# A change to a kernel

A Trainium2 kernel in raw Bass. Each change is traced through the code before it is run; then its result is given, and at the end why.

## The inputs

From the reference program:

~~~python
kernel_name = 'mk_rec_standalone_d1_rec_r8_24cf80'
~~~

The reference program's inputs, by name, type and shape:

~~~text
r_target_item: int32 [256, 2]
r_hist_item: int32 [256, 200, 2]
r_neg_hist_item: int32 [256, 200, 2]
r_hist_valid_lens: int32 [256]
r_sparse_feature: int32 [256, 8]
L0_rec_dense_feature: float32 [256, 16]
L0_rec_emb: float32 [12500, 32]
L0_rec_gru_wih: float32 [192, 64]
L0_rec_gru_whh: float32 [192, 64]
L0_rec_gru_bih: float32 [192]
L0_rec_gru_bhh: float32 [192]
L0_rec_augru_wih: float32 [192, 64]
L0_rec_augru_whh: float32 [192, 64]
L0_rec_augru_bih: float32 [192]
L0_rec_augru_bhh: float32 [192]
L0_rec_att_w1: float32 [256, 64]
L0_rec_att_b1: float32 [64]
L0_rec_att_w2: float32 [64, 16]
L0_rec_att_b2: float32 [16]
L0_rec_att_w3: float32 [16, 1]
L0_rec_att_b3: float32 [1]
L0_rec_bn_gamma: float32 [336]
L0_rec_bn_beta: float32 [336]
L0_rec_dnn_w1: float32 [336, 256]
L0_rec_dnn_b1: float32 [256]
L0_rec_dnn_w2: float32 [256, 128]
L0_rec_dnn_b2: float32 [128]
L0_rec_out_w: float32 [128, 1]
L0_rec_out_b: float32 [1]
~~~

## The kernel

This version passes the check below. Parts that the changes do not touch are left out, as marked.

~~~python
from contextlib import ExitStack
import concourse.bass as bass
from concourse import mybir
F32 = mybir.dt.float32
BF16 = mybir.dt.bfloat16
I32 = mybir.dt.int32
U32 = mybir.dt.uint32
ALU = mybir.AluOpType
ACT = mybir.ActivationFunctionType
AX = mybir.AxisListType
B, T, E, V = 256, 200, 32, 12500
D = 2 * E
HALF = D
P = 128
NSP = 8
ND = 16
HID1, HID2 = 256, 128
ATT1, ATT2 = 64, 16
BN_EPS = 1e-5
MASKED = 1e9
UN = 8
BODIES = T // UN
SLOTS = 2 * T + UN
MISC = 2 + NSP + 1
IDX = 2 * T
R_, Z_, N_ = 0, 1, 2
GRU, AUG = 0, 1
def build_dien(nc, lens_row, lens_col, ints, dense, emb, gate_w, gate_b, att_w1, att_b1, att_w2, att_b2,
               att_w3, att_b3, bn_par, w1, b1, w2, b2, out_w, out_b, out):
    ctx = ExitStack()
    with ctx:
        def sb(name, shape, dt=F32):
            return ctx.enter_context(nc.sbuf_tensor(name, shape, dt))
        def bank(name):
            return ctx.enter_context(nc.psum_tensor(name, [P, 512], F32))
        def sem(name):
            return ctx.enter_context(nc.semaphore(name))
        slot_x = sb("slot_x", [P, SLOTS, D])
        hist_a = sb("hist_a", [P, UN + 1 + T + 2, D])
        fetched = sb("fetched", [P, UN, D])
        slot_idx = sb("slot_idx", [P, 2 * T, 2], U32)
        stage_idx = sb("stage_idx", [P, UN, 2], U32)
        misc_idx = sb("misc_idx", [P, 2, 2 + NSP], U32)
        spare = [(UN + 1 + 3) * D]
        def early(shape, dt=F32, rows_=P):
            n = 1
            for k in shape:
                n *= k
            words = n if dt != BF16 else n // 2
            flat = hist_a[:, :, :].rearrange("p k d -> p (k d)")[0:rows_, spare[0]:spare[0] + words]
            spare[0] += words
            assert spare[0] <= (UN + 1 + T) * D
            flat = flat if dt == F32 else flat.bitcast(dt)
            return flat if len(shape) == 1 else flat.rearrange("p (a b) -> p a b", a=shape[0])
# ... lines 55 to 67 left out
        iota_p = sb("iota_p", [P, 1])
# ... lines 69 to 72 left out
        ends = sb("ends", [P, 2])
        ends_i = sb("ends_i", [1, 2], I32)
        ends_f = sb("ends_f", [1, 2])
        gate_open = sb("gate_open", [P, 1])
        table_call = sb("table_call", [P, 1])
        ident = sb("ident", [P, P])
        ones_b = sb("ones_b", [P, P], BF16)
        gw = sb("gw", [P, 12, P])
        minus_r = sb("minus_r", [P, P])
# ... lines 82 to 105 left out
        att_bc = sb("att_bc", [P, 2 * UN, 2 * D])
        r_t = sb("r_t", [P, 2 * D])
        z_t = sb("z_t", [P, 2 * D])
        az_t = sb("az_t", [P, 2 * D])
        m_t = sb("m_t", [P, 2 * D])
        n_t = sb("n_t", [P, 2 * D])
        v_t = sb("v_t", [P, 2 * D])
        keep_t = sb("keep_t", [P, 2 * D])
        state = sb("state", [P, 2, 2 * D])
# ... lines 115 to 135 left out
        bank_r = [bank(f"bank_r{q}") for q in range(2)]
        bank_z = [bank(f"bank_z{q}") for q in range(2)]
        bank_n = [bank(f"bank_n{q}") for q in range(2)]
# ... lines 139 to 141 left out
        att_dram = nc.dram_tensor("att_dram", [2, 2, 2 * T + UN, D], F32, kind="Internal").ap()
# ... lines 143 to 153 left out
        s_stage = sem("s_stage")
        s_pair = [sem(f"s_pair{p}") for p in range(4)]
        s_target = sem("s_target")
        s_sparse = sem("s_sparse")
        s_turned = sem("s_turned")
        s_filed = sem("s_filed")
# ... lines 160 to 166 left out
        s_zero_b = sem("s_zero_b")
# ... lines 168 to 181 left out
        s_pd = [sem(f"s_pd{c}") for c in range(2)]
        s_bc = sem("s_bc")
        s_bc_both = sem("s_bc_both")
        s_stored = sem("s_stored")
        s_spt = sem("s_spt")
        s_feat = sem("s_feat")
        s_dt = sem("s_dt")
# ... lines 189 to 212 left out
                self.keep_ok = sem(f"{name}_keep_ok")
                self.v_ok = sem(f"{name}_v_ok")
        alone = Steps("alone")
        beside = Steps("beside")
        both = Steps("both")
        def cols(tile, pair, off=0, u=0):
            if not pair:
                return tile[:, off + u % 2 * D:off + (u % 2 + 1) * D]
            four = tile[:, off:off + 4 * D].rearrange("p (k d) -> p k d", d=D)
            return four[:, 0:4:3, :] if u % 2 == 0 else four[:, 1:3, :]
        def own(tile, pair):
            return tile[:, :].rearrange("p (c d) -> p c d", d=D) if pair else tile[:, 0:D]
        def blocks(tile, first, n):
            flat = tile[:, :, :].rearrange("p k d -> p (k d)")
            return flat[:, bass.ds(limited(first * D, 0, flat.shape[1] - n * D), n * D)]
        def b_slot(top, u):
            return top - 1 - u
        def pair_of_states(c, base, u):
            return blocks(hist_a, base + (UN + 1 + u), 2) if c == 0 else blocks(slot_x, b_slot(base, u + 1), 2)
        def pair_of_inputs(c, base, u):
            return blocks(slot_x, base + u, 2) if c == 0 else blocks(slot_x, b_slot(base, u + 1), 2)
        def bounds(eng):
            eng.wait_ge(s_bounds, 1)
            slots = eng.value_load(ends_i[0:1, 0:1], min_val=T + UN, max_val=2 * T)
            steps = eng.value_load(ends_i[0:1, 1:2], min_val=1, max_val=T)
            n_slots = eng.snap((slots + (UN - 1)) >> 3)
            n_b = eng.snap((steps + (UN - 1)) >> 3)
            return n_slots, n_b
        def limited(value, low, high):
            return value if isinstance(value, int) else value.with_bounds(min_val=low, max_val=high)
        block = ctx.enter_context(nc.Block())
        @block.sync
        def _(sp):
# ... lines 246 to 271 left out
            def save_att(c):
                flat = att_dram[c, :, 0:T, :]
                sp.wait_ge(s_ptc[c], 1)
                n = 0
                for k in range(4):
                    row, left = k * P, min(P, 2 * T - k * P)
                    while left:
                        s, t0 = row // T, row % T
                        m = min(left, T - t0)
                        at = row - k * P
                        sp.dma_start(flat[s, t0:t0 + m, :], prob_t[at:at + m, k, :]).then_inc(s_pd[c], 16)
                        row, left, n = row + m, left - m, n + 1
                sp.wait_ge(s_pd[c], 16 * n)
            def load_att(c, first, at, landed):
                for s in range(2):
                    src = att_dram[c, s, bass.ds(first, UN), :].rearrange("(a t) d -> a t d", a=1)
                    sp.dma_start(att_bc[s * D:(s + 1) * D, bass.ds(at, UN), c * D:(c + 1) * D],
                                 src.to_broadcast([D, UN, D])).then_inc(landed, 16)
# ... lines 290 to 293 left out
            with sp.Fori(0, n_b) as i:
                first = held(sp, "first", (i + 1) * UN, UN, T + UN)
                at = held(sp, "at", ((i + 1) & 1) * UN, 0, UN)
                sp.wait_ge(beside.az_ok, i * UN + 1)
                sp.wait_ge(s_bc, i * 32 + 32)
                load_att(0, first, at, s_bc)
            save_att(1)
            first = held(sp, "first_a", n_b * UN, UN, T)
            sp.wait_ge(beside.az_ok, n_b * UN)
            sp.wait_ge(s_bc, n_b * 32 + 32)
            load_att(0, first, 0, s_bc_both)
            load_att(1, 0, 0, s_bc_both)
# ... lines 306 to 318 left out
        def _(pool):
# ... lines 320 to 333 left out
            def gather(dst, idx):
                return nc.gpsimd.indirect_dma_start(
                    out=dst, out_offset=None, in_=emb[:, :],
                    in_offset=bass.IndirectOffsetOnAxis(ap=idx, axis=0))
            flat_idx = slot_idx[:, :, :].rearrange("p k f -> p (k f)")
            def fetch_half(i, k, first):
                if not first:
                    pool.wait_ge(s_pair[2 * k], i * 64)
                    pool.wait_ge(s_pair[2 * k + 1], i * 64)
                nc.gpsimd.tensor_copy(stage_idx[:, :, :].rearrange("p k f -> p (k f)")[:, k * UN:(k + 1) * UN],
                                      flat_idx[:, bass.ds(i * (2 * UN) + k * UN, UN)]).then_inc(s_stage, 1)
                pool.wait_ge(s_stage, i * 2 + (k + 1))
                if not first:
                    pool.wait_ge(s_turned, i * 2 + (k - 1))
                nc.gpsimd.tensor_tensor(gate_open[:, :], iota_p[:, :], iota_p[:, :], ALU.add)
                for q in range(4):
                    for f in range(2):
                        slot = 4 * k + q
                        gather(fetched[:, slot, f * E:(f + 1) * E],
                               stage_idx[:, slot, f:f + 1]).then_inc(s_pair[slot // 2], 16)
            pool.wait_ge(s_table, 1)
            fetch_half(0, 0, True)
            fetch_half(0, 1, True)
            for c in range(2):
                for f in range(2):
                    gather(target[:, c, f * E:(f + 1) * E], misc_idx[:, c, f:f + 1]).then_inc(s_target, 16)
            n_slots, n_b = bounds(pool)
            with pool.Fori(1, n_slots) as i:
                i = pool.snap(limited(i, 1, 2 * BODIES - 1))
                fetch_half(i, 0, False)
                fetch_half(i, 1, False)
            with pool.Fori(0, n_b) as i:
                base = pool.snap(i * UN)
                top = pool.snap(limited(n_slots * UN - base, UN, 2 * T))
                for u in range(UN):
                    pool.wait_ge(beside.state_ok, base + (u + 2))
                    nc.gpsimd.tensor_copy(blocks(slot_x, b_slot(top, u), 1),
                                          state[:, (u + 1) % 2, D:2 * D]).then_inc(s_stored, 1)
            for c in range(2):
                for f in range(NSP):
                    gather(sparse[:, c, f * E:(f + 1) * E], misc_idx[:, c, 2 + f:3 + f]).then_inc(s_sparse, 16)
        @block.tensor
        def _(pe):
# ... lines 377 to 396 left out
            def turn(m, k, q):
                pe.wait_ge(s_pair[2 * k + q], m * 64 + 64)
                if q == 0 and not (isinstance(m, int) and m == 0):
                    pe.wait_ge(s_filed, m * 8 + (4 * k - 3))
                pair = fetched[:, 4 * k + 2 * q:4 * k + 2 * q + 2, :].rearrange("p k d -> p (k d)")
                done = nc.tensor.transpose(turn_bank[k][:, P * q:P * (q + 1)], pair, ident[:, :])
                if q == 1:
                    done.then_inc(s_turned, 1)
            def seed(to, off, c, bias, w, x):
                at = off + c * P
                mm(to[:, at:at + P], bias_w[:, bias, :], ones_b[:, :], start=at == 0, stop=w is None,
                   skip_group_check=True)
                if w is not None:
                    mm(to[:, at:at + P], gw[:, w, :], x, start=False, stop=True, skip_group_check=True)
            def seed_rz(q, kind, c, x):
                seed(bank_r[q], 0, c, 4 * kind + R_, 6 * kind + R_, x)
                seed(bank_z[q], 0, c, 4 * kind + Z_, 6 * kind + Z_, x)
            def seed_n(q, kind, c, x):
                seed(bank_n[q], 0, c, 4 * kind + 2, 6 * kind + N_, x)
                seed(bank_n[q], 4 * D, c, 4 * kind + 3, None, None)
            def add_state(to, off, c, u, w, h):
                if c is None:
                    dst = cols(to, True, off, u)
                else:
                    at = off + c * P + (u % 2 if c == 0 else 1 - u % 2) * D
                    dst = to[:, at:at + D]
                return mm(dst, w, h, start=False, stop=True, skip_group_check=True)
            def att_layer1(c, base, p, n1):
                pe.wait_ge(s_qh[c], n1)
                pe.wait_ge(s_a1[c], n1)
                to = bank_1[:, 0:P]
                mm(to, aw1[:, 1, :], pair_of_states(c, base, 2 * p), start=True, stop=False)
                mm(to, aw1[:, 3, :], qh[:, p % 2, :, :], start=False, stop=True).then_inc(s_l1[c], 1)
            def att_layer2(c, p, n1, body1):
                pe.wait_ge(s_a1[c], n1 + 1)
                if p == 0:
                    pe.wait_ge(s_sc[c], body1)
                mm(bank_2[:, 0:P], aw2[:, p, :], att1[:, :], start=p == 0, stop=p == 3,
                   skip_group_check=True).then_inc(s_l2[c], 1)
            def att_layer3(c, body1):
                pe.wait_ge(s_a2[c], body1)
                mm(bank_2[:, P:P + 8], att2[:, :], aw3[:, :], start=True, stop=True,
                   skip_group_check=True).then_inc(s_l3[c], 1)
            def att_extras(c, base, i, u):
                if u % 2 == 0:
                    att_layer1(c, base, u // 2, i * 4 + (u // 2 + 1))
                else:
                    att_layer2(c, u // 2, i * 4 + (u // 2 + 1), i + 1)
                if u == UN - 1:
                    att_layer3(c, i + 1)
# ... lines 447 to 466 left out
            def phase1(i, turning):
                base = pe.snap(i * UN) if not isinstance(i, int) else i * UN
                for u in range(UN):
                    q, t1 = u // 2 % 2, base + (u + 1)
                    pe.wait_ge(alone.state_ok, t1)
                    h = blocks(hist_a, base + (UN + u), 1)
                    add_state(bank_r[0], 0, 0, u, gw[:, 3 + R_, :], h).then_inc(alone.r_mm, 1)
                    add_state(bank_n[q], 4 * D, 0, u, gw[:, 3 + N_, :], h).then_inc(alone.n_mm, 1)
                    add_state(bank_z[0], 0, 0, u, gw[:, 3 + Z_, :], h).then_inc(alone.z_mm, 1)
                    if turning and u % 2:
                        turn(i + 1, u // 4, u // 2 % 2)
                    att_extras(0, base - UN, i, u)
# ... lines 479 to 500 left out
            def att_turn(c):
                pe.wait_ge(s_prob[c], 1)
                flat = prob[:, :, :].rearrange("p s t -> p (s t)")
                for k in range(4):
                    n = min(P, 2 * T - k * P)
                    last = nc.tensor.transpose(bank_2[0:n, k * D:(k + 1) * D], flat[:, k * P:k * P + n],
                                               ident[0:D, 0:D])
                last.then_inc(s_pt[c], 1)
# ... lines 509 to 511 left out
               skip_group_check=True).then_inc(s_l3[1], 1)
            pe.wait_ge(alone.state_ok, T + 1)
            pe.wait_ge(s_filed, n_slots * 8 + 1)
            def seed_chain(q, kind, c, x):
                seed_rz(q, kind, c, x)
                seed_n(q, kind, c, x)
            first_top = limited(n_slots * UN, T + UN, 2 * T)
            seed_chain(0, AUG, 0, pair_of_states(0, 0, 0))
            seed_chain(0, GRU, 1, pair_of_inputs(1, first_top, 0))
            pe.wait_ge(s_zero_b, 1)
            with pe.Fori(0, n_b) as i:
                base = pe.snap(i * UN)
                top = pe.snap(limited(n_slots * UN - base, UN, 2 * T))
                for u in range(UN):
                    q = u // 2 % 2
                    pe.wait_ge(beside.state_ok, base + (u + 1))
                    for to, off, g, done in ((bank_r, 0, R_, beside.r_mm), (bank_n, 4 * D, N_, beside.n_mm),
                                             (bank_z, 0, Z_, beside.z_mm)):
                        add_state(to[q], off, 0, u, gw[:, 6 + 3 + g, :], state[:, u % 2, 0:D])
                        add_state(to[q], off, 1, u, gw[:, 3 + g, :], state[:, u % 2, D:2 * D]).then_inc(done, 1)
                    if u % 2 == 0:
                        seed_chain(1 - q, AUG, 0, pair_of_states(0, base, u + 2))
                    else:
                        seed_chain(1 - q, GRU, 1, pair_of_inputs(1, top, u + 1))
                    if u == 0:
                        pe.wait_ge(s_stored, base + 2)
                    att_extras(1, top + UN, i, u)
            top = pe.snap(limited(n_slots * UN - n_b * UN, 0, 2 * T))
            pe.wait_ge(s_stored, n_b * UN + 2)
            for u in range(UN):
                att_extras(1, top + UN, n_b, u)
            done = pe.snap(limited(n_b * UN, UN, T))
            first = pe.snap(sp_min(pe, "first_pair", done, T - UN))
            pe.wait_ge(beside.n_ok, n_b * UN)
            seed_chain(0, AUG, 0, pair_of_states(0, first, 0))
            seed_chain(0, AUG, 1, pair_of_inputs(1, first_top, 0))
            att_turn(1)
            n_rest = pe.snap(sp_max(pe, BODIES - n_b, n_b))
            with pe.Fori(0, n_rest) as i:
# ... lines 551 to 553 left out
                for u in range(UN):
                    q, t1 = u // 2 % 2, begun + (u + 1)
                    pe.wait_ge(both.keep_ok, t1)
                    add_state(bank_r[q], 0, None, u, minus_r[:, :], keep_t[:, :])
                    pe.wait_ge(both.v_ok, t1)
                    add_state(bank_r[q], 0, None, u, gw[:, 9 + R_, :], v_t[:, :]).then_inc(both.r_mm, 1)
                    pe.wait_ge(both.state_ok, t1)
                    h = state[:, u % 2, :]
                    add_state(bank_n[q], 4 * D, None, u, gw[:, 9 + N_, :], h).then_inc(both.n_mm, 1)
                    add_state(bank_z[q], 0, None, u, gw[:, 9 + Z_, :], h).then_inc(both.z_mm, 1)
                    if u % 2 == 0:
                        seed_chain(1 - q, AUG, 0, pair_of_states(0, base, u + 2))
                    else:
                        seed_chain(1 - q, AUG, 1, pair_of_inputs(1, top, u + 1))
            pe.wait_ge(s_sparse, 16 * 2 * NSP)
            pe.wait_ge(s_ptc[1], 1)
            for c in range(2):
# ... lines 571 to 593 left out
        def _(act):
            A = nc.scalar.activation
            def file_piece(m, k, n):
                e, s = n // 2, n % 2
                if n == 0:
                    act.wait_ge(s_turned, m * 2 + (k + 1))
                src = turn_bank[k][e * D:(e + 1) * D, 0:2 * P].rearrange("p (q c) -> p q c", q=2)[:, :, s * D:(s + 1) * D]
                dst = slot_x[s * D:(s + 1) * D, bass.ds(m * UN + (4 * k + e), 2, step=2), :]
                A(dst, src, ACT.Copy).then_inc(s_filed, 1)
            def sig_r(s, bank_, u, pair, t1):
                act.wait_ge(s.r_mm, t1)
                A(own(r_t, pair), cols(bank_, pair, 0, u), ACT.Sigmoid).then_inc(s.r_ok, 1)
            def sig_z(s, bank_, u, pair, t1):
                act.wait_ge(s.z_mm, t1)
                A(own(z_t, pair), cols(bank_, pair, 0, u), ACT.Sigmoid).then_inc(s.z_ok, 1)
            def tanh(s, bank_, u, pair, t1):
                act.wait_ge(s.pre_ok, t1)
                A(own(n_t, pair), cols(bank_, pair, 0, u), ACT.Tanh).then_inc(s.n_ok, 1)
            def att_relu1(c, i, p):
                n1 = i * 4 + (p + 1)
                act.wait_ge(s_l1q[c], n1)
                act.wait_ge(s_l2[c], n1)
                A(att1[:, :], bank_1[:, 0:P], ACT.Relu).then_inc(s_a1[c], 1)
            def att_relu2(c, i):
                act.wait_ge(s_l2[c], i * 4 + 5)
                A(att2[:, :], bank_2[:, 0:P], ACT.Relu, bias=ab2[:, :]).then_inc(s_a2[c], 1)
            def load_gate_functions():
                A(table_call[:, :], iota_p[:, :], ACT.Sigmoid)
# ... lines 622 to 666 left out
            def exps(c):
                act.wait_ge(s_max[c], 1)
                for s in range(2):
                    last = A(prob[:, s, :], score[c][:, s, 2 * UN:], ACT.Exp, bias=smx[:, s:s + 1],
                             accum_out=ssum[:, s:s + 1])
                last.then_inc(s_exp[c], 1)
                load_gate_functions()
            exps(0)
            with act.Fori(0, n_b) as i:
                base = act.snap(i * UN)
                for u in range(UN):
                    q, t1 = u // 2 % 2, base + (u + 1)
                    sig_r(beside, bank_r[q], u, True, t1)
                    if u % 2:
                        att_relu1(1, i, u // 2)
                    sig_z(beside, bank_z[q], u, True, t1)
                    tanh(beside, bank_n[q], u, True, t1)
                    if u == UN - 1:
                        att_relu2(1, i)
            for p in range(4):
# ... lines 687 to 705 left out
        def _(dve):
            v = nc.vector
            count = [0]
            def link(ins):
                count[0] += 1
                ins.then_inc(s_dve, 1)
                dve.wait_ge(s_dve, count[0])
# ... lines 713 to 756 left out
                                     from_b[:, 0:T, f], ALU.subtract))
                link(v.tensor_tensor(rows[:, f, 0:T], rows[:, f, 0:T], keep_a, ALU.mult))
                link(v.tensor_tensor(slot_idx[:, 0:T, f], rows[:, f, 0:T], from_b[:, 0:T, f], ALU.add))
            v.tensor_copy(slot_idx[:, T:, :].rearrange("p k f -> p (k f)"),
                          from_b[:, T:, :].rearrange("p k f -> p (k f)")).then_inc(s_table, 1)
            dve.wait_ge(s_weights, 128)
            v.memset(bias_w[:, :, :].rearrange("p g c -> p (g c)").bitcast(F32), 0.0)
# ... lines 764 to 790 left out
            v.memset(feat[2][0:D, :], 0.0)
            v.memset(mv[:, :, :], 0.0)
            v.memset(state[:, 0, :], 0.0)
            v.memset(att_bc[:, :, D:2 * D], 1.0)
            first_counts = [s_filed, s_stored, s_stored, alone.state_ok, beside.state_ok]
            for c in range(2):
                first_counts += [s_qh[c], s_a1[c], s_l2[c]]
            for k, free in enumerate(first_counts):
# ... lines 799 to 804 left out
            def sums(s, bank_, u, pair, t1):
                dve.wait_ge(s.r_ok, t1)
                dve.wait_ge(s.n_mm, t1)
                v.tensor_tensor(own(m_t, pair), cols(bank_, pair, 4 * D, u), own(r_t, pair),
                                ALU.mult).then_inc(s.mul_ok, 1)
                dve.wait_ge(s.mul_ok, t1)
                v.tensor_tensor(cols(bank_, pair, 0, u), own(m_t, pair), cols(bank_, pair, 0, u),
                                ALU.add).then_inc(s.pre_ok, 1)
            def kept(s, n, w, before, t1):
                return v.scalar_tensor_tensor(keep_t[:, 0:n], w[:, 0:n], -1.0, before, ALU.add,
                                              ALU.mult).then_inc(s.keep_ok, 1)
            def new_state(s, n, w, after, t1, lead):
                dve.wait_ge(s.n_ok, t1)
                v.tensor_tensor(v_t[:, 0:n], w[:, 0:n], n_t[:, 0:n], ALU.mult).then_inc(s.v_ok, 1)
                dve.wait_ge(s.v_ok, t1 + lead)
                dve.wait_ge(s.keep_ok, t1 + lead)
                v.tensor_tensor(after, v_t[:, 0:n], keep_t[:, 0:n], ALU.subtract).then_inc(s.state_ok, 1)
            def pair_step(s, u, flip, t1, lead):
                sums(s, bank_n[u // 2 % 2], u, True, t1)
                dve.wait_ge(s.z_ok, t1)
                a = blocks(att_bc, flip * (UN * 2) + 2 * u, 2)
                v.tensor_tensor(az_t[:, :], z_t[:, :], a, ALU.mult).then_inc(s.az_ok, 1)
                dve.wait_ge(s.az_ok, t1)
                kept(s, 2 * D, az_t, state[:, u % 2, :], t1)
                if s is beside:
                    dve.wait_ge(s_stored, t1)
                new_state(s, 2 * D, az_t, state[:, (u + 1) % 2, :], t1, lead)
            def att_query(c, base, p):
                twice = query[c][:, :].rearrange("p (o d) -> p o d", o=1).to_broadcast([P, 2, D])
                v.tensor_tensor(qh[:, p % 2, :, :], twice,
                                pair_of_states(c, base, 2 * p).rearrange("p (o d) -> p o d", o=2),
                                ALU.mult).then_inc(s_qh[c], 1)
            def file_scores(c, i):
                dve.wait_ge(s_l3[c], i + 1)
                src = bank_2[:, P:P + 8].rearrange("p (g s) -> p s g", s=2)
                for e in range(2):
                    at = e if c == 0 else 1 - e
                    to = limited(i * UN + at, 0, UN + T + at)
                    last = v.tensor_copy(score[c][:, :, bass.ds(to, 4, step=2)], src[e * D:(e + 1) * D])
                last.then_inc(s_sc[c], 1)
            def att_add_query(c, i, p):
                twice = hq[c][:, :].rearrange("p (o d) -> p o d", o=1).to_broadcast([P, 2, D])
                to = bank_1[:, 0:P].rearrange("p (o d) -> p o d", o=2)
                dve.wait_ge(s_l1[c], i * 4 + (p + 1))
                v.tensor_tensor(to, to, twice, ALU.add).then_inc(s_l1q[c], 1)
            def att_extras(c, base, i, u):
                back, here = base
                if u % 2 == 0:
                    att_add_query(c, i, u // 2)
                if u == 1:
                    file_scores(c, i)
                if u % 2 and u < UN - 1:
                    att_query(c, back, (u + 1) // 2)
                if u == UN - 1 and here is not None:
                    att_query(c, here, 0)
            def phase1(i):
                base = dve.snap(i * UN) if not isinstance(i, int) else i * UN
                for u in range(UN):
                    t1 = base + (u + 1)
                    sums(alone, bank_n[u // 2 % 2], u, False, t1)
                    dve.wait_ge(alone.z_ok, t1)
                    kept(alone, D, z_t, blocks(hist_a, base + (UN + u), 1), t1)
                    new_state(alone, D, z_t, blocks(hist_a, base + (UN + 1 + u), 1), t1, 0)
                    if u == UN - 1:
                        dve.wait_ge(alone.state_ok, base + 3)
                    att_extras(0, (base - UN, base), i, u)
# ... lines 871 to 899 left out
            with dve.Fori(0, n_b) as i:
                base = dve.snap(i * UN)
                top = dve.snap(limited(n_slots * UN - base, UN, 2 * T))
                flip = dve.snap(i & 1)
                dve.wait_ge(s_bc, i * 32 + 32)
                for u in range(UN):
                    pair_step(beside, u, flip, base + (u + 1), 0)
                    if u == UN - 1:
                        dve.wait_ge(s_stored, base + 4)
                    att_extras(1, (top + UN, top), i, u)
            top = dve.snap(limited(n_slots * UN - n_b * UN, 0, 2 * T))
            for u in range(UN):
                att_extras(1, (top + UN, None), n_b, u)
            file_scores(1, n_b + 1)
            dve.wait_ge(s_stored, n_b * UN + 2)
            dve.wait_ge(beside.state_ok, n_b * UN + 1)
            link(v.memset(state[:, 0, D:2 * D], 0.0))
            v.tensor_copy(v_t[:, :], state[:, 0, :]).then_inc(both.v_ok, 1)
            v.memset(keep_t[:, :], 0.0).then_inc(both.keep_ok, 1)
# ... lines 919 to 921 left out
            with dve.Fori(0, n_rest) as i:
                begun = dve.snap(i * UN)
                flip = dve.snap(i & 1)
                dve.wait_ge(s_bc_both, i * 64 + 64)
                for u in range(UN):
                    pair_step(both, u, flip, begun + (u + 1), 1)
            dve.wait_ge(s_spt, 1)
            dve.wait_ge(both.state_ok, n_rest * UN + 1)
            for c in range(2):
# ... lines 931 to 953 left out
def held(eng, name, value, low, high):
    out = eng.alloc_register(name)
    eng.reg_mov(out, eng.to_reg(value))
    return bass.RuntimeValue.of_register_unchecked(out, min_val=low, max_val=high)
def sp_max(eng, a, b):
    out = eng.alloc_register("larger")
    eng.reg_alu(out, eng.to_reg(a), eng.to_reg(b), ALU.max)
    return bass.RuntimeValue.of_register_unchecked(out, min_val=BODIES // 2, max_val=BODIES)
def sp_min(eng, name, a, b):
    out = eng.alloc_register(name)
    eng.reg_alu(out, eng.to_reg(a), b, ALU.min)
    return bass.RuntimeValue.of_register_unchecked(out, min_val=0, max_val=b)
def _twice(w):
    import numpy as np
    n, m = w.shape
    o = np.zeros((2 * n, 2 * m), w.dtype)
    o[:n, :m] = w
    o[n:, m:] = w
    return o
def kernel(**inputs):
# ... lines 974 to 1024 left out
    aps = [nc.dram_tensor(k, a.shape, mybir.dt.from_np(a.dtype), kind="ExternalInput").ap()
           for k, a in arrays.items()]
    out = nc.dram_tensor("out", (1, B), F32, kind="ExternalOutput").ap()
# ... lines 1028 to 1031 left out
~~~

## The check

Each version is built for the chip and then run in the instruction-level simulator with its race detector on. The run must end, and the outputs must be finite and agree with the reference within bounds. A version can fail by a data race, a semaphore race, a deadlock, NaN or inf, wrong values, a read of memory that it has not written, or a refusal by the build. The simulator fills memory that was never written with NaN and refuses most reads of bytes that still belong to an earlier tile.

## Change 1, to the kernel above

~~~diff
--- before.py
+++ after.py
@@ -38,7 +38,7 @@
         slot_x = sb("slot_x", [P, SLOTS, D])
         hist_a = sb("hist_a", [P, UN + 1 + T + 2, D])
         fetched = sb("fetched", [P, UN, D])
-        slot_idx = sb("slot_idx", [P, 2 * T, 2], U32)
+        slot_idx = sb("slot_idx", [P, 2 * T + 2, 2], U32)
         stage_idx = sb("stage_idx", [P, UN, 2], U32)
         misc_idx = sb("misc_idx", [P, 2, 2 + NSP], U32)
         spare = [(UN + 1 + 3) * D]
@@ -73,7 +73,6 @@
         ends = sb("ends", [P, 2])
         ends_i = sb("ends_i", [1, 2], I32)
         ends_f = sb("ends_f", [1, 2])
-        gate_open = sb("gate_open", [P, 1])
         table_call = sb("table_call", [P, 1])
         ident = sb("ident", [P, P])
         ones_b = sb("ones_b", [P, P], BF16)
@@ -182,7 +181,6 @@
         s_pd = [sem(f"s_pd{c}") for c in range(2)]
         s_bc = sem("s_bc")
         s_bc_both = sem("s_bc_both")
-        s_stored = sem("s_stored")
         s_spt = sem("s_spt")
         s_feat = sem("s_feat")
         s_dt = sem("s_dt")
@@ -213,13 +211,17 @@
                 self.keep_ok = sem(f"{name}_keep_ok")
                 self.v_ok = sem(f"{name}_v_ok")
         alone = Steps("alone")
-        beside = Steps("beside")
+        aug_a = Steps("aug_a")
+        gru_b = Steps("gru_b")
         both = Steps("both")
         def cols(tile, pair, off=0, u=0):
             if not pair:
                 return tile[:, off + u % 2 * D:off + (u % 2 + 1) * D]
             four = tile[:, off:off + 4 * D].rearrange("p (k d) -> p k d", d=D)
             return four[:, 0:4:3, :] if u % 2 == 0 else four[:, 1:3, :]
+        def chain_cols(c, off, u):
+            at = off + (u % 2 if c == 0 else 1 - u % 2) * D
+            return slice(at, at + D)
         def own(tile, pair):
             return tile[:, :].rearrange("p (c d) -> p c d", d=D) if pair else tile[:, 0:D]
         def blocks(tile, first, n):
@@ -294,12 +296,12 @@
             with sp.Fori(0, n_b) as i:
                 first = held(sp, "first", (i + 1) * UN, UN, T + UN)
                 at = held(sp, "at", ((i + 1) & 1) * UN, 0, UN)
-                sp.wait_ge(beside.az_ok, i * UN + 1)
+                sp.wait_ge(aug_a.az_ok, i * UN + 1)
                 sp.wait_ge(s_bc, i * 32 + 32)
                 load_att(0, first, at, s_bc)
             save_att(1)
             first = held(sp, "first_a", n_b * UN, UN, T)
-            sp.wait_ge(beside.az_ok, n_b * UN)
+            sp.wait_ge(aug_a.az_ok, n_b * UN)
             sp.wait_ge(s_bc, n_b * 32 + 32)
             load_att(0, first, 0, s_bc_both)
             load_att(1, 0, 0, s_bc_both)
@@ -336,39 +338,35 @@
                     out=dst, out_offset=None, in_=emb[:, :],
                     in_offset=bass.IndirectOffsetOnAxis(ap=idx, axis=0))
             flat_idx = slot_idx[:, :, :].rearrange("p k f -> p (k f)")
-            def fetch_half(i, k, first):
+            staged = stage_idx[:, :, :].rearrange("p k f -> p (k f)")
+            def stage(i, p):
+                nc.gpsimd.tensor_copy(staged[:, 4 * p:4 * p + 4],
+                                      flat_idx[:, bass.ds(i * (2 * UN) + 4 * p, 4)]).then_inc(s_stage, 1)
+            def fetch_pair(i, p, first):
+                nxt, j = (p + 1) % 4, i + (p + 1) // 4
                 if not first:
-                    pool.wait_ge(s_pair[2 * k], i * 64)
-                    pool.wait_ge(s_pair[2 * k + 1], i * 64)
-                nc.gpsimd.tensor_copy(stage_idx[:, :, :].rearrange("p k f -> p (k f)")[:, k * UN:(k + 1) * UN],
-                                      flat_idx[:, bass.ds(i * (2 * UN) + k * UN, UN)]).then_inc(s_stage, 1)
-                pool.wait_ge(s_stage, i * 2 + (k + 1))
-                if not first:
-                    pool.wait_ge(s_turned, i * 2 + (k - 1))
-                nc.gpsimd.tensor_tensor(gate_open[:, :], iota_p[:, :], iota_p[:, :], ALU.add)
-                for q in range(4):
+                    pool.wait_ge(s_turned, i * 4 + (p - 3))
+                if not first or p == 3:
+                    pool.wait_ge(s_pair[nxt], j * 64)
+                pool.wait_ge(s_stage, i * 4 + (p + 1))
+                stage(j, nxt)
+                for slot in (2 * p, 2 * p + 1):
                     for f in range(2):
-                        slot = 4 * k + q
                         gather(fetched[:, slot, f * E:(f + 1) * E],
-                               stage_idx[:, slot, f:f + 1]).then_inc(s_pair[slot // 2], 16)
+                               stage_idx[:, slot, f:f + 1]).then_inc(s_pair[p], 16)
             pool.wait_ge(s_table, 1)
-            fetch_half(0, 0, True)
-            fetch_half(0, 1, True)
+            stage(0, 0)
+            for p in range(4):
+                fetch_pair(0, p, True)
             for c in range(2):
                 for f in range(2):
                     gather(target[:, c, f * E:(f + 1) * E], misc_idx[:, c, f:f + 1]).then_inc(s_target, 16)
             n_slots, n_b = bounds(pool)
             with pool.Fori(1, n_slots) as i:
                 i = pool.snap(limited(i, 1, 2 * BODIES - 1))
-                fetch_half(i, 0, False)
-                fetch_half(i, 1, False)
-            with pool.Fori(0, n_b) as i:
-                base = pool.snap(i * UN)
-                top = pool.snap(limited(n_slots * UN - base, UN, 2 * T))
-                for u in range(UN):
-                    pool.wait_ge(beside.state_ok, base + (u + 2))
-                    nc.gpsimd.tensor_copy(blocks(slot_x, b_slot(top, u), 1),
-                                          state[:, (u + 1) % 2, D:2 * D]).then_inc(s_stored, 1)
+                for p in range(4):
+                    fetch_pair(i, p, False)
+            pool.wait_ge(s_stage, n_slots * 4 + 1)
             for c in range(2):
                 for f in range(NSP):
                     gather(sparse[:, c, f * E:(f + 1) * E], misc_idx[:, c, 2 + f:3 + f]).then_inc(s_sparse, 16)
@@ -400,26 +398,22 @@
                     pe.wait_ge(s_filed, m * 8 + (4 * k - 3))
                 pair = fetched[:, 4 * k + 2 * q:4 * k + 2 * q + 2, :].rearrange("p k d -> p (k d)")
                 done = nc.tensor.transpose(turn_bank[k][:, P * q:P * (q + 1)], pair, ident[:, :])
-                if q == 1:
-                    done.then_inc(s_turned, 1)
-            def seed(to, off, c, bias, w, x):
-                at = off + c * P
+                done.then_inc(s_turned, 1)
+            def seed(to, at, bias, w, x):
                 mm(to[:, at:at + P], bias_w[:, bias, :], ones_b[:, :], start=at == 0, stop=w is None,
                    skip_group_check=True)
                 if w is not None:
                     mm(to[:, at:at + P], gw[:, w, :], x, start=False, stop=True, skip_group_check=True)
-            def seed_rz(q, kind, c, x):
-                seed(bank_r[q], 0, c, 4 * kind + R_, 6 * kind + R_, x)
-                seed(bank_z[q], 0, c, 4 * kind + Z_, 6 * kind + Z_, x)
-            def seed_n(q, kind, c, x):
-                seed(bank_n[q], 0, c, 4 * kind + 2, 6 * kind + N_, x)
-                seed(bank_n[q], 4 * D, c, 4 * kind + 3, None, None)
-            def add_state(to, off, c, u, w, h):
-                if c is None:
-                    dst = cols(to, True, off, u)
-                else:
-                    at = off + c * P + (u % 2 if c == 0 else 1 - u % 2) * D
-                    dst = to[:, at:at + D]
+            def seed_rz(q, kind, at, x):
+                seed(bank_r[q], at, 4 * kind + R_, 6 * kind + R_, x)
+                seed(bank_z[q], at, 4 * kind + Z_, 6 * kind + Z_, x)
+            def seed_n(q, kind, at, x):
+                seed(bank_n[q], at, 4 * kind + 2, 6 * kind + N_, x)
+                seed(bank_n[q], 4 * D + at, 4 * kind + 3, None, None)
+            def seed_all(q, kind, at, x):
+                seed_rz(q, kind, at, x)
+                seed_n(q, kind, at, x)
+            def add_state(dst, w, h):
                 return mm(dst, w, h, start=False, stop=True, skip_group_check=True)
             def att_layer1(c, base, p, n1):
                 pe.wait_ge(s_qh[c], n1)
@@ -470,9 +464,9 @@
                     q, t1 = u // 2 % 2, base + (u + 1)
                     pe.wait_ge(alone.state_ok, t1)
                     h = blocks(hist_a, base + (UN + u), 1)
-                    add_state(bank_r[0], 0, 0, u, gw[:, 3 + R_, :], h).then_inc(alone.r_mm, 1)
-                    add_state(bank_n[q], 4 * D, 0, u, gw[:, 3 + N_, :], h).then_inc(alone.n_mm, 1)
-                    add_state(bank_z[0], 0, 0, u, gw[:, 3 + Z_, :], h).then_inc(alone.z_mm, 1)
+                    add_state(cols(bank_r[0], False, 0, u), gw[:, 3 + R_, :], h).then_inc(alone.r_mm, 1)
+                    add_state(cols(bank_n[q], False, 4 * D, u), gw[:, 3 + N_, :], h).then_inc(alone.n_mm, 1)
+                    add_state(cols(bank_z[0], False, 0, u), gw[:, 3 + Z_, :], h).then_inc(alone.z_mm, 1)
                     if turning and u % 2:
                         turn(i + 1, u // 4, u // 2 % 2)
                     att_extras(0, base - UN, i, u)
@@ -512,39 +506,47 @@
                skip_group_check=True).then_inc(s_l3[1], 1)
             pe.wait_ge(alone.state_ok, T + 1)
             pe.wait_ge(s_filed, n_slots * 8 + 1)
-            def seed_chain(q, kind, c, x):
-                seed_rz(q, kind, c, x)
-                seed_n(q, kind, c, x)
             first_top = limited(n_slots * UN, T + UN, 2 * T)
-            seed_chain(0, AUG, 0, pair_of_states(0, 0, 0))
-            seed_chain(0, GRU, 1, pair_of_inputs(1, first_top, 0))
-            pe.wait_ge(s_zero_b, 1)
-            with pe.Fori(0, n_b) as i:
+            seed_all(0, AUG, 0, pair_of_states(0, 0, 0))
+            seed_all(1, GRU, 0, pair_of_inputs(1, first_top, 0))
+            def chain_step(s, c, kind, u, t1, h):
+                pe.wait_ge(s.state_ok, t1)
+                for to, off, g, done in ((bank_r, 0, R_, s.r_mm), (bank_n, 4 * D, N_, s.n_mm), (bank_z, 0, Z_, s.z_mm)):
+                    add_state(to[c][:, chain_cols(c, off, u)], gw[:, 6 * kind + 3 + g, :], h).then_inc(done, 1)
+            def chain_seed(s, c, kind, t1, x):
+                pe.wait_ge(s.r_ok, t1)
+                pe.wait_ge(s.z_ok, t1)
+                seed_rz(c, kind, 0, x)
+                pe.wait_ge(s.n_ok, t1)
+                seed_n(c, kind, 0, x)
+            def phase2(i, first):
                 base = pe.snap(i * UN)
                 top = pe.snap(limited(n_slots * UN - base, UN, 2 * T))
                 for u in range(UN):
-                    q = u // 2 % 2
-                    pe.wait_ge(beside.state_ok, base + (u + 1))
-                    for to, off, g, done in ((bank_r, 0, R_, beside.r_mm), (bank_n, 4 * D, N_, beside.n_mm),
-                                             (bank_z, 0, Z_, beside.z_mm)):
-                        add_state(to[q], off, 0, u, gw[:, 6 + 3 + g, :], state[:, u % 2, 0:D])
-                        add_state(to[q], off, 1, u, gw[:, 3 + g, :], state[:, u % 2, D:2 * D]).then_inc(done, 1)
-                    if u % 2 == 0:
-                        seed_chain(1 - q, AUG, 0, pair_of_states(0, base, u + 2))
+                    chain_step(aug_a, 0, AUG, u, base + (u + 1), state[:, u % 2, 0:D])
+                    if u % 2 == 0 and not (first and u == 0):
+                        chain_seed(gru_b, 1, GRU, base + u, pair_of_inputs(1, top, u))
+                    if u % 2:
+                        att_layer2(1, u // 2, i * 4 + (u // 2 + 1), i + 1)
+                    if u == UN - 1:
+                        att_layer3(1, i + 1)
+                    chain_step(gru_b, 1, GRU, u, base + (u + 1), blocks(slot_x, b_slot(top, u - 1), 1))
+                    if u % 2:
+                        chain_seed(aug_a, 0, AUG, base + (u + 1), pair_of_states(0, base, u + 1))
                     else:
-                        seed_chain(1 - q, GRU, 1, pair_of_inputs(1, top, u + 1))
-                    if u == 0:
-                        pe.wait_ge(s_stored, base + 2)
-                    att_extras(1, top + UN, i, u)
+                        att_layer1(1, top + UN, u // 2, i * 4 + (u // 2 + 1))
+            pe.wait_ge(s_zero_b, 1)
+            phase2(0, True)
+            with pe.Fori(1, n_b) as i:
+                phase2(pe.snap(limited(i, 1, BODIES - 1)), False)
             top = pe.snap(limited(n_slots * UN - n_b * UN, 0, 2 * T))
-            pe.wait_ge(s_stored, n_b * UN + 2)
+            pe.wait_ge(gru_b.state_ok, n_b * UN + 1)
             for u in range(UN):
                 att_extras(1, top + UN, n_b, u)
             done = pe.snap(limited(n_b * UN, UN, T))
             first = pe.snap(sp_min(pe, "first_pair", done, T - UN))
-            pe.wait_ge(beside.n_ok, n_b * UN)
-            seed_chain(0, AUG, 0, pair_of_states(0, first, 0))
-            seed_chain(0, AUG, 1, pair_of_inputs(1, first_top, 0))
+            seed_all(0, AUG, 0, pair_of_states(0, first, 0))
+            seed_all(0, AUG, P, pair_of_inputs(1, first_top, 0))
             att_turn(1)
             n_rest = pe.snap(sp_max(pe, BODIES - n_b, n_b))
             with pe.Fori(0, n_rest) as i:
@@ -554,17 +556,17 @@
                 for u in range(UN):
                     q, t1 = u // 2 % 2, begun + (u + 1)
                     pe.wait_ge(both.keep_ok, t1)
-                    add_state(bank_r[q], 0, None, u, minus_r[:, :], keep_t[:, :])
+                    add_state(cols(bank_r[q], True, 0, u), minus_r[:, :], keep_t[:, :])
                     pe.wait_ge(both.v_ok, t1)
-                    add_state(bank_r[q], 0, None, u, gw[:, 9 + R_, :], v_t[:, :]).then_inc(both.r_mm, 1)
+                    add_state(cols(bank_r[q], True, 0, u), gw[:, 9 + R_, :], v_t[:, :]).then_inc(both.r_mm, 1)
                     pe.wait_ge(both.state_ok, t1)
                     h = state[:, u % 2, :]
-                    add_state(bank_n[q], 4 * D, None, u, gw[:, 9 + N_, :], h).then_inc(both.n_mm, 1)
-                    add_state(bank_z[q], 0, None, u, gw[:, 9 + Z_, :], h).then_inc(both.z_mm, 1)
+                    add_state(cols(bank_n[q], True, 4 * D, u), gw[:, 9 + N_, :], h).then_inc(both.n_mm, 1)
+                    add_state(cols(bank_z[q], True, 0, u), gw[:, 9 + Z_, :], h).then_inc(both.z_mm, 1)
                     if u % 2 == 0:
-                        seed_chain(1 - q, AUG, 0, pair_of_states(0, base, u + 2))
+                        seed_all(1 - q, AUG, 0, pair_of_states(0, base, u + 2))
                     else:
-                        seed_chain(1 - q, AUG, 1, pair_of_inputs(1, top, u + 1))
+                        seed_all(1 - q, AUG, P, pair_of_inputs(1, top, u + 1))
             pe.wait_ge(s_sparse, 16 * 2 * NSP)
             pe.wait_ge(s_ptc[1], 1)
             for c in range(2):
@@ -596,7 +598,7 @@
             def file_piece(m, k, n):
                 e, s = n // 2, n % 2
                 if n == 0:
-                    act.wait_ge(s_turned, m * 2 + (k + 1))
+                    act.wait_ge(s_turned, m * 4 + (2 * k + 2))
                 src = turn_bank[k][e * D:(e + 1) * D, 0:2 * P].rearrange("p (q c) -> p q c", q=2)[:, :, s * D:(s + 1) * D]
                 dst = slot_x[s * D:(s + 1) * D, bass.ds(m * UN + (4 * k + e), 2, step=2), :]
                 A(dst, src, ACT.Copy).then_inc(s_filed, 1)
@@ -675,12 +677,17 @@
             with act.Fori(0, n_b) as i:
                 base = act.snap(i * UN)
                 for u in range(UN):
-                    q, t1 = u // 2 % 2, base + (u + 1)
-                    sig_r(beside, bank_r[q], u, True, t1)
-                    if u % 2:
-                        att_relu1(1, i, u // 2)
-                    sig_z(beside, bank_z[q], u, True, t1)
-                    tanh(beside, bank_n[q], u, True, t1)
+                    for c, s in ((0, aug_a), (1, gru_b)):
+                        mine, t1 = slice(c * D, (c + 1) * D), base + (u + 1)
+                        at = chain_cols(c, 0, u)
+                        act.wait_ge(s.r_mm, t1)
+                        A(r_t[:, mine], bank_r[c][:, at], ACT.Sigmoid).then_inc(s.r_ok, 1)
+                        act.wait_ge(s.z_mm, t1)
+                        A(z_t[:, mine], bank_z[c][:, at], ACT.Sigmoid).then_inc(s.z_ok, 1)
+                        act.wait_ge(s.pre_ok, t1)
+                        A(n_t[:, mine], bank_n[c][:, at], ACT.Tanh).then_inc(s.n_ok, 1)
+                        if c == 0 and u % 2:
+                            att_relu1(1, i, u // 2)
                     if u == UN - 1:
                         att_relu2(1, i)
             for p in range(4):
@@ -757,7 +764,8 @@
                                      from_b[:, 0:T, f], ALU.subtract))
                 link(v.tensor_tensor(rows[:, f, 0:T], rows[:, f, 0:T], keep_a, ALU.mult))
                 link(v.tensor_tensor(slot_idx[:, 0:T, f], rows[:, f, 0:T], from_b[:, 0:T, f], ALU.add))
-            v.tensor_copy(slot_idx[:, T:, :].rearrange("p k f -> p (k f)"),
+            v.memset(slot_idx[:, 2 * T:, :], 0)
+            v.tensor_copy(slot_idx[:, T:2 * T, :].rearrange("p k f -> p (k f)"),
                           from_b[:, T:, :].rearrange("p k f -> p (k f)")).then_inc(s_table, 1)
             dve.wait_ge(s_weights, 128)
             v.memset(bias_w[:, :, :].rearrange("p g c -> p (g c)").bitcast(F32), 0.0)
@@ -791,8 +799,7 @@
             v.memset(feat[2][0:D, :], 0.0)
             v.memset(mv[:, :, :], 0.0)
             v.memset(state[:, 0, :], 0.0)
-            v.memset(att_bc[:, :, D:2 * D], 1.0)
-            first_counts = [s_filed, s_stored, s_stored, alone.state_ok, beside.state_ok]
+            first_counts = [s_filed, alone.state_ok, aug_a.state_ok, gru_b.state_ok]
             for c in range(2):
                 first_counts += [s_qh[c], s_a1[c], s_l2[c]]
             for k, free in enumerate(first_counts):
@@ -819,16 +826,35 @@
                 dve.wait_ge(s.v_ok, t1 + lead)
                 dve.wait_ge(s.keep_ok, t1 + lead)
                 v.tensor_tensor(after, v_t[:, 0:n], keep_t[:, 0:n], ALU.subtract).then_inc(s.state_ok, 1)
-            def pair_step(s, u, flip, t1, lead):
-                sums(s, bank_n[u // 2 % 2], u, True, t1)
+            def both_step(u, flip, t1):
+                sums(both, bank_n[u // 2 % 2], u, True, t1)
+                dve.wait_ge(both.z_ok, t1)
+                a = blocks(att_bc, flip * (UN * 2) + 2 * u, 2)
+                v.tensor_tensor(az_t[:, :], z_t[:, :], a, ALU.mult).then_inc(both.az_ok, 1)
+                dve.wait_ge(both.az_ok, t1)
+                kept(both, 2 * D, az_t, state[:, u % 2, :], t1)
+                new_state(both, 2 * D, az_t, state[:, (u + 1) % 2, :], t1, 1)
+            def chain_step(s, c, w, before, after, u, t1, flip):
+                mine = slice(c * D, (c + 1) * D)
+                dve.wait_ge(s.r_ok, t1)
+                dve.wait_ge(s.n_mm, t1)
+                v.tensor_tensor(m_t[:, mine], bank_n[c][:, chain_cols(c, 4 * D, u)], r_t[:, mine],
+                                ALU.mult).then_inc(s.mul_ok, 1)
+                dve.wait_ge(s.mul_ok, t1)
+                to = bank_n[c][:, chain_cols(c, 0, u)]
+                v.tensor_tensor(to, m_t[:, mine], to, ALU.add).then_inc(s.pre_ok, 1)
                 dve.wait_ge(s.z_ok, t1)
-                a = blocks(att_bc, flip * (UN * 2) + 2 * u, 2)
-                v.tensor_tensor(az_t[:, :], z_t[:, :], a, ALU.mult).then_inc(s.az_ok, 1)
-                dve.wait_ge(s.az_ok, t1)
-                kept(s, 2 * D, az_t, state[:, u % 2, :], t1)
-                if s is beside:
-                    dve.wait_ge(s_stored, t1)
-                new_state(s, 2 * D, az_t, state[:, (u + 1) % 2, :], t1, lead)
+                if c == 0:
+                    v.tensor_tensor(az_t[:, mine], z_t[:, mine], blocks(att_bc, flip * (UN * 2) + 2 * u, 1),
+                                    ALU.mult).then_inc(s.az_ok, 1)
+                    dve.wait_ge(s.az_ok, t1)
+                v.scalar_tensor_tensor(keep_t[:, mine], w[:, mine], -1.0, before, ALU.add,
+                                       ALU.mult).then_inc(s.keep_ok, 1)
+                dve.wait_ge(s.n_ok, t1)
+                v.tensor_tensor(v_t[:, mine], w[:, mine], n_t[:, mine], ALU.mult).then_inc(s.v_ok, 1)
+                dve.wait_ge(s.v_ok, t1)
+                dve.wait_ge(s.keep_ok, t1)
+                v.tensor_tensor(after, v_t[:, mine], keep_t[:, mine], ALU.subtract).then_inc(s.state_ok, 1)
             def att_query(c, base, p):
                 twice = query[c][:, :].rearrange("p (o d) -> p o d", o=1).to_broadcast([P, 2, D])
                 v.tensor_tensor(qh[:, p % 2, :, :], twice,
@@ -903,16 +929,17 @@
                 flip = dve.snap(i & 1)
                 dve.wait_ge(s_bc, i * 32 + 32)
                 for u in range(UN):
-                    pair_step(beside, u, flip, base + (u + 1), 0)
+                    chain_step(aug_a, 0, az_t, state[:, u % 2, 0:D], state[:, (u + 1) % 2, 0:D], u, base + (u + 1), flip)
+                    chain_step(gru_b, 1, z_t, blocks(slot_x, b_slot(top, u - 1), 1), blocks(slot_x, b_slot(top, u), 1),
+                               u, base + (u + 1), None)
                     if u == UN - 1:
-                        dve.wait_ge(s_stored, base + 4)
+                        dve.wait_ge(gru_b.state_ok, base + 3)
                     att_extras(1, (top + UN, top), i, u)
             top = dve.snap(limited(n_slots * UN - n_b * UN, 0, 2 * T))
             for u in range(UN):
                 att_extras(1, (top + UN, None), n_b, u)
             file_scores(1, n_b + 1)
-            dve.wait_ge(s_stored, n_b * UN + 2)
-            dve.wait_ge(beside.state_ok, n_b * UN + 1)
+            dve.wait_ge(aug_a.state_ok, n_b * UN + 1)
             link(v.memset(state[:, 0, D:2 * D], 0.0))
             v.tensor_copy(v_t[:, :], state[:, 0, :]).then_inc(both.v_ok, 1)
             v.memset(keep_t[:, :], 0.0).then_inc(both.keep_ok, 1)
@@ -924,7 +951,7 @@
                 flip = dve.snap(i & 1)
                 dve.wait_ge(s_bc_both, i * 64 + 64)
                 for u in range(UN):
-                    pair_step(both, u, flip, begun + (u + 1), 1)
+                    both_step(u, flip, begun + (u + 1))
             dve.wait_ge(s_spt, 1)
             dve.wait_ge(both.state_ok, n_rest * UN + 1)
             for c in range(2):
~~~

### Trace

1. The hunks, in diff order.
 - `slot_idx` grows by two entries, 16 bytes per partition.
 - `gate_open` and `s_stored` go.
 - `beside` becomes `aug_a` and `gru_b`; `chain_cols` is new.
 - SP waits move to `aug_a.az_ok`.
 - Pool: `fetch_half` becomes `stage`/`fetch_pair` (`s_stage`, `s_turned`, `s_pair`), and the copy of chain B's state into `slot_x` goes.
 - PE: `s_turned` rises on every transpose; the `seed*` and `add_state` signatures change; `phase2` uses bank `c` for chain `c` and inlines chain 1's attention calls.
 - ACT: `file_piece` threshold; per-chain sigmoids and tanh.
 - DVE: memset of the `slot_idx` tail; `att_bc` memset removed; `first_counts` shortened; `both_step` and `chain_step` replace `pair_step`; waits on `s_stored` replaced.

2. Pool staging, first trips. `stage(0, 0)` brings `s_stage` to 1. `fetch_pair(0, 0)` waits for 1, stages pair 1, and gathers pair 0. At p=3, nxt=0 and j=1, so the wait is `s_pair[0]` >= 64, which is the four gathers of 16 that read staged pair 0. A middle trip, i=5, p=2, waits `s_turned` >= 19: 16 from m=0..3 plus three of m=4, so pair 2 has been transposed. The last trip, i=49, p=3, stages flat words 800..803, and `slot_idx` has 804. The memset covers 800..803. It precedes the copy that raises `s_table` on VectorE, whose queue the Trainium skill (PSUM page) calls strict FIFO. The final wait `n_slots * 4 + 1` equals the number of stagings. These counts balance.

3. Does losing the `gate_open` instruction let a gather run ahead of its waits? The call `stage(j, nxt)` now stands after all the waits and before the gathers on the same queue. The gathers' own indices were staged one call earlier and are covered by `pool.wait_ge(s_stage, i * 4 + (p + 1))`. Closed.

4. `file_piece` waits `m * 4 + (2 * k + 2)`. For m=0, k=0 that is 2, both transposes of bank k; for k=1 it is 4. This agrees with one increment per transpose.

5. Seeds and columns. `seed_all(1, GRU, 0, ...)` starts bank 1 at column 0 with `start=True`, then seeds columns 256..383 of `bank_n[1]` without it. `chain_cols(1, 0, 0)` gives 64..127 and u=1 gives 0..63. That matches `pair_of_inputs`, which puts slot u+1 first and slot u second. Weights: `6 * kind + 3 + g` is 9+g for AUG and 3+g for GRU, as before.

6. Can a reseed hit columns or banks still in use? `chain_seed` for chain B at u=2 waits `r_ok`, `z_ok` and `n_ok` at base+2, so steps 0 and 1 have been consumed. VectorE's access to `bank_n` precedes `pre_ok`, which precedes the tanh. Closed for both chains.

7. Chain B's state now lives in `slot_x`. Step u writes `b_slot(top, u)`, whose input the seed read earlier on PE, ahead of the matmuls that raise `gru_b.r_mm`. Step 0 of body 0 reads slot `top`, i.e. `b_slot(top, -1)`. The old body-0 attention already read slots top..top+7 through `pair_of_states(1, top + UN, 2 * p)`, so they were written in the passing version; the writer is presumably behind `s_zero_b`, in lines left out. Whether that slot is zero is not shown and is not guessed at.

8. The waits between the queues at i=0, u=0. PE runs `chain_step(aug_a)`, skips the B seed, runs `chain_step(gru_b)`, then `att_layer1` for p=0. DVE runs the A step, the B step, then `att_add_query(1, 0, 0)`, raising `s_l1q[1]` to 1. ACT runs A's three functions, then B's. Nothing blocks here.

9. At i=0, u=1, PE order is:
 - `chain_step(aug_a, 0, AUG, u, base + (u + 1), ...)`
 - `att_layer2(1, u // 2, i * 4 + (u // 2 + 1), i + 1)`
 - `chain_step(gru_b, 1, GRU, u, ...)`

 The old loop called `att_extras` after the matmuls of both chains. Inside `att_layer2`, p=0 executes `pe.wait_ge(s_sc[c], body1)`, i.e. `s_sc[1]` >= 1. Which instruction gives that count?

10. The printed increment of `s_sc` is in `file_scores`: `last.then_inc(s_sc[c], 1)`. For chain 1, body 0, DVE calls it from `att_extras` under `if u == 1`. In the new DVE loop this call follows both `chain_step(aug_a, ...)` and `chain_step(gru_b, ...)` of u=1. The B step begins with `dve.wait_ge(s.r_ok, t1)`, with t1=2. `gru_b.r_ok` reaches 2 after ACT's `act.wait_ge(s.r_mm, t1)`, again 2. `gru_b.r_mm` reaches 2 only at PE's `chain_step(gru_b)` of u=1, which stands behind the `s_sc[1]` wait in PE's program.

 The cycle: PE `att_layer2` needs `s_sc[1]`; that needs DVE `file_scores`; that stands behind DVE's B step; that needs ACT's B sigmoid; that needs PE's B matmuls, after `att_layer2`.

11. Could `s_sc[1]` already hold 1? `first_counts` lists `s_qh`, `s_a1` and `s_l2`, not `s_sc`. The extra count goes to `s_l3[1]`, by a PE matmul whose tail is printed, so `file_scores(1, 0)` can pass `s_l3` >= 1. Lines 871 to 899 of DVE are left out. If `s_sc[1]` had carried a head start there, the old wait at body i would have been met by body i-1's filing. Then the old PE write to `bank_2` at u=1 would have had nothing ordering it after DVE's read of `bank_2[:, P:P + 8]`: ACT's `att_relu1` waits for nothing of DVE's later than the u=0 `s_l1q`. The Trainium skill (PSUM page) states that two engines in one bank and quadrant at once collide, even on disjoint columns. The passing version's protection therefore rests on the exact count, and no head start exists.

12. Does `att_layer2`'s other wait matter? `s_a1[1]` >= 2 needs `att_relu1(1, 0, 0)`, which ACT issues after A's tanh of u=1 and before B's sigmoid. A's part of DVE does not need B's u=1 matmuls, so this wait is met and only `s_sc` blocks. For p=1..3 there is no `s_sc` wait, so u=3, 5 and 7 would not block.

13. Remaining places. In `both`, `bank[0]` is free after the last `chain_seed(aug_a)` and bank 1 after `gru_b.state_ok` >= n_b*8+1. `att_bc` columns D.. lose their 1.0, but `both` loads them through `load_att(1, 0, 0, s_bc_both)`, and chain B uses `z_t` directly. SP's waits on `aug_a.az_ok` have the same counts as before.

14. Weighing. The cycle of step 10 contains no timing choice: it closes in the first body at u=1 on every schedule. Slot `top` in step 7 is only an unseen line. The forecast is that PE stops at `s_sc[1]` >= 1, with DVE and ACT waiting on `gru_b`, and the run cannot end.

Verdict before the run: it deadlocks (chance of passing: 4 in 100).

### Result

The version deadlocked.

~~~text
DeadlockException: Deadlock detected!
simulate(): machine quiescent with 12 timeline(s) still parked — deadlock:
  Core 0: PE waits for DVE, DVE waits for ACT, ACT waits for PE.
  The program has branches, so an instruction said to be still to come may never run.
  Core 0: PE is stuck at I-1104 (Matmult, kernel.py:428): s_sc1 (Sem144) is 0 and must be >= 1. DVE I-3399 (TensorCopy, kernel.py:869) would add 1, but comes 12 instructions after I-3372, where DVE is stuck; 2 more instructions would add to it.
  Core 0: DVE is stuck at I-3372 (EventSemaphore, just before kernel.py:841): gru_b_r_ok (Sem202) is 1 and must be >= 2. ACT I-2432 (Activation, kernel.py:684) adds 1 on each pass of its loop, and ACT is stuck in that loop at I-2453; 7 more instructions would add to it.
  Core 0: ACT is stuck at I-2453 (Activation, kernel.py:684): gru_b_r_mm (Sem199) is 1 and must be >= 2. PE I-1114 (Matmult, kernel.py:417) would add 1, but comes 2 instructions after I-1104, where PE is stuck; 14 more instructions would add to it.
  Core 0: PL is stuck at I-4103 (EventSemaphore, just after kernel.py:337): barrier_Po
~~~

## Trying a fix

Step 10 found this cycle: `s_sc1` 0 of 1, `gru_b_r_ok` and `gru_b_r_mm` 1 of 2. `att_layer3` repeats the slip at u=7: its `s_a2` comes from `att_relu2`, behind chain B's tanh. Both calls must follow PE's `chain_step(gru_b, ...)`.

~~~diff
--- before.py
+++ after.py
@@ -527,11 +527,10 @@
                     if u % 2 == 0 and not (first and u == 0):
                         chain_seed(gru_b, 1, GRU, base + u, pair_of_inputs(1, top, u))
-                    if u % 2:
-                        att_layer2(1, u // 2, i * 4 + (u // 2 + 1), i + 1)
-                    if u == UN - 1:
-                        att_layer3(1, i + 1)
                     chain_step(gru_b, 1, GRU, u, base + (u + 1), blocks(slot_x, b_slot(top, u - 1), 1))
                     if u % 2:
                         chain_seed(aug_a, 0, AUG, base + (u + 1), pair_of_states(0, base, u + 1))
+                        att_layer2(1, u // 2, i * 4 + (u // 2 + 1), i + 1)
+                        if u == UN - 1:
+                            att_layer3(1, i + 1)
                     else:
                         att_layer1(1, top + UN, u // 2, i * 4 + (u // 2 + 1))
~~~

Chain B's matmuls of u=1 now precede the `s_sc` wait, so ACT and DVE can finish that step and `file_scores` runs. At u=7 they likewise precede the `s_a2` wait, so `att_relu2` can run. No count changes, and `att_layer2` still precedes `att_layer3`. The remaining risk is a fault hidden behind the deadlock, chiefly whether slot `top` holds zero when chain B starts; the printed counts otherwise balance. Chance of passing: 82 in 100.

The patched version passed the check.

The pass confirms that both cycles are absent from the patched version, which was not run on a chip. It does not prove the `att_layer3` move separately: no run reached that wait in the place that change 1 gave it, and a head start on `s_a2` could only be in left-out lines. The patch cures the deadlock and keeps the split chains. It gives up issuing attention layers 2 and 3 between the two chains' matmuls; they also follow chain A's reseed, which the cure did not need.

## Why change 1 failed

The rule comes from the code and the message: an engine that stops at a wait does not reach the instructions behind it. Before the change PE's `att_extras` followed the matmuls of both chains, so the same waits in `att_layer2` and `att_layer3` were harmless.

A chip would hang too: the waits are real semaphore waits, and the Trainium skill's page on debugging hangs lists unsatisfiable waits as a cause.

The trace in hindsight. Steps 9 and 10 decided it. Step 11's doubt about a head start is settled by the message.

Step 12 is false in "u=3, 5 and 7 would not block". At u=7 PE runs `att_layer3(1, i + 1)` before chain B's matmuls, and it waits for `s_a2[1]` >= 1 in body 0. By the printed lines that is a second cycle, though no run showed it by itself and any head start on `s_a2` would be in left-out lines. The patched version does not have it.

Moving only `file_scores` ahead of chain B's u=1 step on DVE would have opened the first cycle and left this one (not run).

Step 7 left the content of slot `top` to left-out lines. The patched version passed with that slot as it was, so it did no harm in this check; the lines that fill it remain unseen.

To carry over. When work that waits is placed ahead of a step that it used to follow, as here between two split chains, trace each wait of that work to the increment that completes its count, and check that this increment does not depend, through any engine's queue or wait, on the step that the wait now precedes.
